# A change to a kernel

A Trainium2 kernel in raw Bass. Each change is traced through the code before it is run; then its result is given, and at the end why.

## The inputs

The reference program's inputs, by name, type and shape:

~~~text
x: float32 [32, 32, 256]
cond_2048: float32 [32, 256]
L0_cond_W_ih: float32 [256, 768]
L0_cond_W_hh: float32 [256, 768]
L0_cond_b_ih: float32 [768]
L0_cond_b_hh: float32 [768]
L0_ffn_w_router: float32 [256, 128]
L0_ffn_w_gate: float32 [256, 1024]
L0_ffn_w_up: float32 [256, 1024]
L0_ffn_w_down: float32 [128, 256]
L0_ffn_amplitudes: float32 [128, 8, 2]
L0_ffn_expert_scale: float32 [128]
L0_ffn_shared_w_gate: float32 [256, 256]
L0_ffn_shared_w_up: float32 [256, 256]
L0_ffn_shared_w_down: float32 [256, 256]
~~~

## The kernel

This version passes the check below. Parts that the changes do not touch are left out, as marked.

~~~python
from contextlib import ExitStack
import concourse.bass as bass
from concourse import mybir
F32 = mybir.dt.float32
F32R = mybir.dt.float32r
BF16 = mybir.dt.bfloat16
ALU = mybir.AluOpType
ACT = mybir.ActivationFunctionType
B, T, D = 32, 32, 256
P = 128
Q = 32
NJ = P // Q
FJ = D // NJ
KB = D // P
TC = P // B
NC = T // TC
E, K, I = 128, 8, 128
TOPK, EPS = 4, 1e-8
UW = 256
NU = K * I // UW + 1
NB = 3
LOWEST, HIGHEST = -3.0e38, 3.0e38
HN, R, Z, IN = 0, FJ, 2 * FJ, 3 * FJ
WARM = 28
def build(nc, x, cond, w_ih, w_hh, b_ih, b_hh, w_router, w_gate, w_up, w_down, amplitudes, expert_scale,
          sw_gate, sw_up, sw_down, out):
    with ExitStack() as ctx:
        def sb(name, shape, dt=F32):
            return ctx.enter_context(nc.sbuf_tensor(name, shape, dt))
        def bank(name):
            return ctx.enter_context(nc.psum_tensor(name, [P, 512], F32))
        def sem(name):
            return ctx.enter_context(nc.semaphore(name))
        whh = sb("whh", [P, KB, 3 * D])
        wih = sb("wih", [P, KB, 3 * D])
# ... lines 36 to 42 left out
        dlo_w = sb("dlo_w", [P, 3, D], F32R)
        bi4 = sb("bi4", [NJ, 3, FJ])
        bh4 = sb("bh4", [NJ, 3, FJ])
        bsum = sb("bsum", [NJ, 3, 4 * FJ])
        bpart = sb("bpart", [NJ, 3, 4 * FJ], BF16)
        bias3 = sb("bias3", [P, 4 * FJ], BF16)
        empty = sb("empty", [P, 2 * P], BF16)
        pick4 = sb("pick4", [NJ, NJ, Q])
        pick = sb("pick", [P, NJ, Q], BF16)
        ident = sb("ident", [P, P])
        amp = sb("amp", [P, K, 2])
        amp2 = sb("amp2", [P, K, 2])
        pk = sb("pk", [P, K])
        psum_k = sb("psum_k", [P, 1])
        prec = sb("prec", [P, 1])
        scale_e = sb("scale_e", [P, 1])
        mix = sb("mix", [P, K])
        xj = sb("xj", [P, T, FJ])
        xT = sb("xT", [P, T, FJ])
        xtok = sb("xtok", [P, NC, D])
        h0 = sb("h0", [P, FJ])
        hT0 = sb("hT0", [P, FJ])
# ... lines 65 to 92 left out
        half = sb("half", [P, 4 * I])
# ... lines 94 to 98 left out
        gates = [bank("gates0"), bank("gates1")]
        unit_bank = [bank(f"unit{n}") for n in range(NB)]
        route = bank("route")
        turned = bank("turned")
        down = bank("down")
        LOGITS, EMT, COEF = slice(0, 2 * E), slice(2 * E, 3 * E), slice(3 * E, 3 * E + K)
        last_turned, last_down = gates[1], gates[0]
        scaled_up = qc[:, 0:2 * UW].rearrange("p (n c) -> p n c", n=2)
        ld_bias = sem("ld_bias")
        ld_wih = [sem(f"ld_wih{s}") for s in range(KB)]
        ld_whh = [sem(f"ld_whh{s}") for s in range(KB)]
        ld_h0 = sem("ld_h0")
        ld_x0 = sem("ld_x0")
        ld_x1 = sem("ld_x1")
        ld_x2 = sem("ld_x2")
        ld_xtok = sem("ld_xtok")
        ld_mix = sem("ld_mix")
        ld_routed = [sem(f"ld_routed{pair}") for pair in range(2)]
        ld_shared = sem("ld_shared")
        ld_router = sem("ld_router")
        ld_down = sem("ld_down")
        zeroed = sem("zeroed")
        const_ready = sem("const_ready")
# ... lines 122 to 124 left out
        tail_mix = sem("tail_mix")
        bias_step = sem("bias_step")
        mix_step = sem("mix_step")
        x_turned = sem("x_turned")
        w_hi = sem("w_hi")
        w_lo = sem("w_lo")
        w_lo_pool = sem("w_lo_pool")
        gates_ready = sem("gates_ready")
# ... lines 133 to 162 left out
        TOPK_STEPS = 7
        MIX_STEPS = 5
        PIECES = [(0, 0), (1, 0), (0, 1), (1, 1), (2, 0), (2, 1), (3, 0), (3, 1), (4, 0), (4, 1)]
        LO_VECTOR = [0, 2, 3, 4, 7]
        LO_POOL = [1, 5, 6, 8, 9]
        LAST = NC - 1
        block = ctx.enter_context(nc.Block())
        def rows(w, s):
            return w.rearrange("(p s) n -> p s n", s=KB)[:, s, :]
        def natural(tile, columns):
            return tile[:, columns].rearrange("p (c s) -> p c s", s=KB)
        def by_block(tile, a):
            return tile[:, :, a].rearrange("p (s c) -> p c s", s=KB)
        def x_due(c, k):
            return [n for n in range(4, NC) if (n - 3, 1) == (c, k)]
        def unit_order(p):
            return list(range(NU)) if p < NC - 1 else [NU - 1] + list(range(NU - 1))
        def load_x(queue, t0, t1, loaded):
            for j in range(NJ):
                queue.dma_start(xj[Q * j:Q * (j + 1), t0:t1, :], x[:, t0:t1, FJ * j:FJ * (j + 1)]).then_inc(loaded, 16)
        @block.sync
        def _(sp):
            for s in range(KB):
                sp.dma_start(wih[:, s, :], rows(w_ih, s)).then_inc(ld_wih[s], 16)
            for s in range(KB):
                sp.dma_start(whh[:, s, 0:D], rows(w_hh, s)[:, 2 * D:3 * D]).then_inc(ld_whh[s], 16)
                sp.dma_start(whh[:, s, D:3 * D], rows(w_hh, s)[:, 0:2 * D]).then_inc(ld_whh[s], 16)
            load_x(sp, TC, 4 * TC, ld_x1)
            sp.dma_start(rraw[:, :, :], w_router.rearrange("(p s) n -> p s n", s=KB)).then_inc(ld_router, 16)
            for pair in range(2):
                cols = slice(2 * UW * pair, 2 * UW * (pair + 1))
                for a, w in enumerate((w_gate, w_up)):
                    sp.dma_start(wraw[:, :, a, cols], w.rearrange("(p s) n -> p s n", s=KB)[:, :, cols])\
                        .then_inc(ld_routed[pair], 16)
            for a, w in enumerate((sw_gate, sw_up)):
                sp.dma_start(wraw[:, :, a, K * I:K * I + 2 * I], w.rearrange("(p s) n -> p s n", s=KB))\
                    .then_inc(ld_shared, 16)
            sp.dma_start(amp[:, :, :], amplitudes).then_inc(ld_mix, 16)
            sp.dma_start(scale_e[:, :], expert_scale.rearrange("(e o) -> e o", o=1)).then_inc(ld_mix, 16)
            load_x(sp, 4 * TC, T, ld_x2)
            sp.dma_start(draw[:, 0, :], w_down).then_inc(ld_down, 16)
            sp.dma_start(draw[:, 1:3, :], sw_down.rearrange("(s p) n -> p s n", p=P)).then_inc(ld_down, 16)
            for t in range(TC):
                sp.dma_start(xtok[Q * t:Q * (t + 1), :, :],
                             x.rearrange("b (c t) d -> t b c d", t=TC)[t]).then_inc(ld_xtok, 16)
            def store(p):
                sp.wait_ge(out_ready, p + 1)
                sp.dma_start(out.rearrange("b (c t) d -> c t b d", t=TC)[p], ot[:, p % 2, :])\
                    .then_inc(stored[p % 2], 16)
            for p in range(NC):
                store(p)
            for parity in range(2):
                sp.wait_ge(stored[parity], 16 * (NC // 2))
        @block.gpsimd
        def _(pool):
            pool.wait_ge(zeroed, 1)
            pool.affine_select(out=pick4[:, :, :], in_=pick4[:, :, :], compare_op=ALU.not_equal, fill=1.0,
                               base=0, pattern=[[-1, NJ], [0, Q]], channel_multiplier=1).then_inc(const_ready, 1)
            pool.wait_ge(zeroed, 3)
            for a in range(3):
                pool.affine_select(out=pick[:, :, :], in_=pick[:, :, :], compare_op=ALU.not_equal, fill=1.0,
                                   base=-Q * a, pattern=[[-1, NJ], [0, Q]], channel_multiplier=1)\
                    .then_inc(const_ready, 1)
                pool.wait_ge(const_ready, 2 + a)
            pool.affine_select(out=ident[:, :], in_=ident[:, :], compare_op=ALU.not_equal, fill=1.0,
                               base=0, pattern=[[-1, P]], channel_multiplier=1).then_inc(const_ready, 1)
            def halves(t):
                c, k = t // TC, t % TC
                pool.wait_ge(hT_ready, t + 2)
                if k == 0 and c >= 2:
                    pool.wait_ge(unit_ready, NU * (c - 1))
                pool.tensor_copy(hThi[:, c % 2, :, k, :], hT[:, c % 2, :, k, :]).then_inc(hThi_ready, 1)
                pool.wait_ge(hThi_ready, t + 1)
                pool.tensor_tensor(hTlo[:, c % 2, :, k, :], hT[:, c % 2, :, k, :],
                                   hThi[:, c % 2, :, k, :].bitcast(F32), ALU.subtract).then_inc(hTlo_ready, 1)
            def scale_basis(p, part):
                if part == 0:
# ... lines 240 to 257 left out
            def lo_piece(i):
                u, s = PIECES[i]
                cols = slice(UW * u, UW * (u + 1))
                pool.wait_ge(w_hi, i + 2)
                pool.tensor_tensor(wlo[:, s, :, cols], wraw[:, s, :, cols], whi[:, s, :, cols].bitcast(F32),
                                   ALU.subtract).then_inc(w_lo_pool, 1)
            def lo_down():
                pool.wait_ge(w_hi, len(PIECES) + 2)
                pool.tensor_tensor(dlo_w[:, :, :], draw[:, :, :], dhi_w[:, :, :].bitcast(F32), ALU.subtract)\
                    .then_inc(w_lo_pool, 1)
# ... lines 268 to 293 left out
            pool.wait_ge(q_ready, NU * LAST + 4)
            pool.tensor_tensor(quarter[:, :], half[:, 0:2 * I], scaled[:, 4 * I:6 * I], ALU.add).then_inc(tail_mix, 1)
        @block.scalar
        def _(act):
            load_x(act, 0, TC, ld_x0)
            for name, dst in ((b_ih, bi4), (b_hh, bh4)):
                act.dma_start(dst[:, :, :], name.rearrange("(g j c) -> j g c", g=3, j=NJ)).then_inc(ld_bias, 16)
            act.dma_start(h0[:, :], cond.rearrange("b (j c) -> j b c", j=NJ)).then_inc(ld_h0, 16)
            def tanh_rz(t):
                act.wait_ge(gates_ready, t + 1)
                act.activation(trz[:, :], gates[t % 2][:, R:R + 2 * FJ], ACT.Tanh, scale=0.5).then_inc(rz_ready, 1)
                act.wait_ge(rz_ready, t + 1)
                act.activation(by_block(sc_mul, 1), natural(trz, slice(FJ, 2 * FJ)), ACT.Copy, bias=0.5, scale=-0.5)\
                    .then_inc(omz_ready, 1)
            def tanh_n(t):
                act.wait_ge(pre_ready, t + 1)
                act.activation(by_block(sc_add, 0), natural(pre, slice(0, FJ)), ACT.Tanh).then_inc(n_ready, 1)
            def hi_router():
                act.wait_ge(ld_router, 16)
                act.activation(wrouter[:, :, 0, :], rraw[:, :, :], ACT.Copy).then_inc(w_hi, 1)
            def hi_pieces(first, end):
                for u, s in PIECES[first:end]:
                    cols = slice(UW * u, UW * (u + 1))
                    act.wait_ge(ld_routed[u // 2] if u < NU - 1 else ld_shared, 16 * 2)
                    act.activation(whi[:, s, :, cols], wraw[:, s, :, cols], ACT.Copy).then_inc(w_hi, 1)
            def hi_down():
                act.wait_ge(ld_down, 32)
                act.activation(dhi_w[:, :, :], draw[:, :, :], ACT.Copy).then_inc(w_hi, 1)
            def tanh_gate(n):
                act.wait_ge(unit_ready, n + 1)
                if n >= 2:
                    act.wait_ge(p1_ready, n - 1)
                act.activation(th[:, n % 2, :], unit_bank[n % NB][:, 0:UW], ACT.Tanh, scale=0.5)\
                    .then_inc(th_ready, 1)
            def softmax_exp(p):
                act.wait_ge(topk_step, TOPK_STEPS * p + 3)
                act.activation(ex[:, :], lx[:, 0:E], ACT.Exp, bias=negmax[:, :], accum_out=exsum[:, :])\
                    .then_inc(ex_ready, 1)
            def copy_emT(p):
                act.wait_ge(emT_turned, p + 1)
                act.activation(emT[:, :], route[:, EMT], ACT.Copy).then_inc(emT_ready, 1)
            def scale_up(u):
# ... lines 336 to 342 left out
                for k in range(2):
                    last = act.activation(scaled_up[:, u % 2, I * k:I * (k + 1)],
                                          unit_bank[n % NB][:, UW + I * k:UW + I * (k + 1)], ACT.Copy,
                                          scale=coef[:, LAST % 2, 2 * u + k:2 * u + k + 1])
                last.then_inc(up_scaled, 1)
            def hi_turned(p, source, parts, step):
                act.wait_ge(turned_ready, step)
                if p >= 2:
                    act.wait_ge(down_ready, p - 1)
                act.activation(dhi[:, p % 2, parts, :], source[:, 0:3 * P].rearrange("p (a b) -> p a b", a=3)[:, parts],
                               ACT.Copy).then_inc(dhi_ready, 1)
            def slot(c, k):
                p = c - 1
                if c == 0:
                    if k == 1:
                        hi_router()
                        hi_pieces(0, 1)
                    if k == 2:
                        hi_pieces(1, 3)
                    if k == 3:
                        hi_pieces(3, 5)
                elif k == 0:
                    if p >= 1:
                        tanh_gate(NU * p - 1)
                    else:
                        hi_pieces(5, 7)
                elif k == 1:
                    softmax_exp(p)
                    tanh_gate(NU * p)
                    if p == 0:
                        hi_pieces(7, 9)
                elif k == 2:
                    tanh_gate(NU * p + 1)
                    copy_emT(p)
                    if p == 0:
                        hi_pieces(9, 10)
                    else:
                        hi_turned(p - 1, turned, slice(0, 3), p)
                elif k == 3:
                    tanh_gate(NU * p + 2)
                    tanh_gate(NU * p + 3)
                    if p == 0:
                        hi_down()
            for c in range(NC):
                for k in range(TC):
                    t = TC * c + k
                    tanh_rz(t)
# ... lines 390 to 402 left out
            hi_turned(LAST, last_turned, slice(0, 1), LAST + 2)
        @block.tensor
        def _(pe):
            def x_part(t):
                g = gates[t % 2]
                if t % TC == 0 and t > 0:
                    pe.wait_ge(x_turned, {1: 2, 2: 2}.get(t // TC, t // TC))
                for j in range(NJ):
                    which, bias = (pick4[:, j, :], bsum[:, 0, :]) if t == 0 else \
                        (pick[0:2 * Q + NJ, j, :], bias3[0:2 * Q + NJ, :])
                    pe.matmul(g[Q * j:Q * (j + 1), 0:4 * FJ], which, bias,
                              start=True, stop=False, skip_group_check=True)
                for s in range(KB):
                    if t == 0:
                        pe.wait_ge(ld_wih[s], 16)
                    for j in range(NJ):
                        pe.matmul(g[Q * j:Q * (j + 1), R:4 * FJ], xT[:, t, B * s:B * (s + 1)],
                                  wih[:, s, :].rearrange("p (g j c) -> p j g c", g=3, j=NJ)[:, j],
                                  start=False, stop=False, skip_group_check=True)
            def h_part(t):
                pe.wait_ge(hT_ready, t + 1)
                g = gates[t % 2]
                for s in range(KB):
                    if t == 0:
                        pe.wait_ge(ld_whh[s], 32)
                    for j in range(NJ):
                        st = hT0[:, B * s:B * (s + 1)] if t == 0 else hT[:, (t - 1) // TC % 2, s, (t - 1) % TC, :]
                        last = pe.matmul(g[Q * j:Q * (j + 1), HN:HN + 3 * FJ], st,
                                         whh[:, s, :].rearrange("p (g j c) -> p j g c", g=3, j=NJ)[:, j],
                                         start=False, stop=(s == KB - 1), skip_group_check=True)
                last.then_inc(gates_ready, 1)
            def three(dst, p, cols, blocks):
                for s in blocks:
                    for n, (st, w) in enumerate(((hThi, whi), (hThi, wlo), (hTlo, whi))):
                        last = pe.matmul(dst, st[:, p % 2, s, :, :].rearrange("p t b -> p (t b)"), w[:, s, :, cols],
                                         start=(s == 0 and n == 0), stop=(s == KB - 1 and n == 2))
                return last
            def logits(p):
                pe.wait_ge(hThi_ready, TC * (p + 1))
                if p == 0:
                    pe.wait_ge(w_lo, 1)
                else:
                    pe.wait_ge(coef_ready, p)
                for s in range(KB):
                    pe.matmul(route[:, LOGITS], hThi[:, p % 2, s, :, :].rearrange("p t b -> p (t b)"),
                              wrouter[:, s, :, :].rearrange("p a e -> p (a e)"),
                              start=(s == 0), stop=False, skip_group_check=True)
                pe.wait_ge(hTlo_ready, TC * (p + 1))
                for s in range(KB):
                    last = pe.matmul(route[:, 0:E], hTlo[:, p % 2, s, :, :].rearrange("p t b -> p (t b)"),
                                     wrouter[:, s, 0, :], start=False, stop=(s == KB - 1), skip_group_check=True)
                last.then_inc(logits_ready, 1)
            def unit(n, blocks):
                p = n // NU
                u = unit_order(p)[n % NU]
                if p == 0:
                    for s in blocks:
                        i = PIECES.index((u, s))
                        if i in LO_VECTOR:
                            pe.wait_ge(w_lo, LO_VECTOR.index(i) + 2)
                        else:
                            pe.wait_ge(w_lo_pool, LO_POOL.index(i) + 1)
                if n >= NB and 0 in blocks:
                    pe.wait_ge(q_ready, n - NB + 1)
                last = three(unit_bank[n % NB][:, :].rearrange("p (g n) -> p g n", g=2), p,
                             slice(UW * u, UW * (u + 1)), blocks)
                if KB - 1 in blocks:
                    last.then_inc(unit_ready, 1)
            def turn_em(p):
                pe.wait_ge(topk_step, TOPK_STEPS * p + 5)
                pe.transpose(route[:, EMT], em[:, :], ident[:, :]).then_inc(emT_turned, 1)
            def coefficients(p):
                if p == 0:
                    pe.wait_ge(mix_step, 6)
                pe.wait_ge(emT_ready, p + 1)
                pe.matmul(route[:, COEF], emT[:, :], mix[:, :], start=True, stop=True).then_inc(coef_psum, 1)
            def turn_hidden(p):
                pe.wait_ge(q_ready, NU * (p + 1))
                pe.wait_ge(pool_mix, MIX_STEPS * (p + 1))
                if p >= 1:
                    pe.wait_ge(dlo_ready, p)
                pe.transpose(turned[:, 0:P], mixed[:, :], ident[:, :])
                pe.transpose(turned[:, P:2 * P], shared[:, p % 2, 0:P], ident[:, :])
                pe.transpose(turned[:, 2 * P:3 * P], shared[:, p % 2, P:2 * P], ident[:, :]).then_inc(turned_ready, 1)
# ... lines 487 to 497 left out
            def last_shared_turned():
                pe.wait_ge(q_ready, NU * LAST + 1)
                for a in range(1, 3):
                    last = pe.transpose(last_turned[:, P * a:P * (a + 1)], shared[:, LAST % 2, P * (a - 1):P * a],
                                        ident[:, :])
                last.then_inc(turned_ready, 1)
            def last_shared_projected():
                pe.wait_ge(dlo_last, 1)
                for a in range(1, 3):
                    for n, (st, w) in enumerate(((dhi, dhi_w), (dhi, dlo_w), (dlo, dhi_w))):
                        pe.matmul(last_down[:, 0:D], st[:, LAST % 2, a, :], w[:, a, :],
                                  start=(a == 1 and n == 0), stop=False, skip_group_check=True)
            def last_mixed_turned():
                pe.wait_ge(tail_mix, 2)
                for n, part in enumerate((quarter[:, 0:I], quarter[:, I:2 * I], q[:, LAST % 2, 6 * I:7 * I],
# ... lines 513 to 515 left out
                    last = pe.matmul(last_turned[:, 0:P], part, ident[:, :], start=(n == 0), stop=(n == 3))
                last.then_inc(turned_ready, 1)
            def last_mixed_projected():
                pe.wait_ge(dhi_ready, LAST + 2)
                for n, (st, w) in enumerate(((dhi, dhi_w), (dhi, dlo_w), (dlo, dhi_w))):
                    if n == 2:
                        pe.wait_ge(dlo_last, 2)
                    last = pe.matmul(last_down[:, 0:D], st[:, LAST % 2, 0, :], w[:, 0, :],
                                     start=False, stop=(n == 2), skip_group_check=True)
                last.then_inc(down_ready, 1)
            def filler(c, k):
                p = c - 1
                if p >= 0:
                    if k == 0:
                        logits(p)
                        unit(NU * p, range(KB))
                        unit(NU * p + 1, [0])
                    if k == 1:
                        unit(NU * p + 1, [1])
                        unit(NU * p + 2, range(KB))
                    if k == 2:
                        turn_em(p)
                        if p >= 1:
                            turn_hidden(p - 1)
                        unit(NU * p + 3, range(KB))
                        coefficients(p)
                    if k == 3:
                        if p >= 1:
                            project(p - 1)
                        unit(NU * p + 4, range(KB))
            pe.wait_ge(empty_ready, 1)
            for _ in range(WARM):
                pe.matmul(route[:, 0:2 * P], empty[:, 0:P], empty[:, :], start=True, stop=True)
            pe.wait_ge(const_ready, 1)
            pe.wait_ge(bias_step, 3)
            pe.wait_ge(x_turned, 1)
            x_part(0)
            pe.wait_ge(const_ready, 5)
            pe.wait_ge(bias_step, 11)
            for c in range(NC):
                for k in range(TC):
                    t = TC * c + k
                    h_part(t)
                    if t + 1 < T:
                        x_part(t + 1)
                    filler(c, k)
            n = NU * LAST
# ... lines 563 to 577 left out
        @block.vector
        def _(dve):
            dve.memset(empty[:, :], 0.0).then_inc(empty_ready, 1)
            for zeros in (pick4, pick):
                dve.memset(zeros[:, :, :], 0.0).then_inc(zeroed, 1)
            dve.memset(ident[:, :], 0.0).then_inc(zeroed, 1)
            dve.memset(bias3[:, :], 0.0).then_inc(zeroed, 1)
            dve.memset(sc_mul[:, :, :], 0.0).then_inc(zeroed, 1)
            dve.memset(lx[:, E:E + TOPK], LOWEST).then_inc(zeroed, 1)
            dve.memset(keys[:, TOPK:8], LOWEST).then_inc(zeroed, 1)
            dve.wait_ge(ld_bias, 32)
            dve.tensor_copy(bsum[:, 0, HN:HN + FJ], bh4[:, 2, :]).then_inc(bias_step, 1)
            dve.tensor_tensor(bsum[:, 0, R:R + 2 * FJ].rearrange("j (g c) -> j g c", g=2),
                              bi4[:, 0:2, :], bh4[:, 0:2, :], ALU.add).then_inc(bias_step, 1)
            dve.tensor_copy(bsum[:, 0, IN:IN + FJ], bi4[:, 2, :]).then_inc(bias_step, 1)
            dve.wait_ge(bias_step, 3)
            dve.wait_ge(zeroed, 7)
            dve.wait_ge(ld_x0, 16 * NJ)
            dve.transpose(xT[:, 0:TC, :].rearrange("p t (s b) -> p t s b", s=KB),
                          xj[:, 0:TC, :].rearrange("p t (c s) -> p t s c", s=KB)).then_inc(x_turned, 1)
            dve.wait_ge(ld_h0, 16)
            dve.transpose(hT0[:, :].rearrange("p (s b) -> p s b", s=KB), h0[:, :].rearrange("p (c s) -> p s c", s=KB)).then_inc(hT_ready, 1)
            dve.tensor_scalar(hhalf[:, :], h0[:, :], 0.5, None, ALU.mult).then_inc(hhalf_ready, 1)
            for a in range(3):
                dve.tensor_copy(bpart[:, a, :], bsum[:, a, :]).then_inc(bias_step, 1)
                dve.wait_ge(bias_step, 4 + 3 * a)
                dve.tensor_copy(bias3[Q * a:Q * a + NJ, :], bpart[:, a, :]).then_inc(bias_step, 1)
                if a < 2:
                    dve.tensor_tensor(bsum[:, a + 1, :], bsum[:, a, :], bpart[:, a, :], ALU.subtract)\
                        .then_inc(bias_step, 1)
                    dve.wait_ge(bias_step, 6 + 3 * a)
            def gru_step(t):
                c, k = t // TC, t % TC
                g = gates[t % 2]
                dve.wait_ge(rz_ready, t + 1)
                dve.scalar_tensor_tensor(out=m[:, :], in0=trz[:, 0:FJ], scalar=1.0, in1=g[:, HN:HN + FJ],
                                         op0=ALU.add, op1=ALU.mult).then_inc(m_ready, 1)
                dve.wait_ge(m_ready, t + 1)
                dve.scalar_tensor_tensor(out=pre[:, :], in0=m[:, :], scalar=0.5, in1=g[:, IN:IN + FJ],
                                         op0=ALU.mult, op1=ALU.add).then_inc(pre_ready, 1)
                dve.wait_ge(hhalf_ready, t + 1)
                dve.scalar_tensor_tensor(out=by_block(sc_add, 1), in0=natural(trz, slice(FJ, 2 * FJ)), scalar=1.0,
                                         in1=natural(hhalf, slice(0, FJ)),
                                         op0=ALU.add, op1=ALU.mult).then_inc(blend_ready, 1)
                dve.wait_ge(blend_ready, t + 1)
                dve.wait_ge(n_ready, t + 1)
                dve.tensor_tensor_scan(sc_out[:, :, :].rearrange("p f a -> p (f a)"),
                                       sc_mul[:, :, :].rearrange("p f a -> p (f a)"),
                                       sc_add[:, :, :].rearrange("p f a -> p (f a)"),
                                       0.0, ALU.mult, ALU.add).then_inc(h_ready, 1)
                dve.wait_ge(h_ready, t + 1)
                if k == 0 and c >= 2:
                    dve.wait_ge(hTlo_ready, TC * (c - 1))
                dve.transpose(hT[:, c % 2, :, k, :], sc_out[:, :, 1]).then_inc(hT_ready, 1)
                dve.tensor_scalar(natural(hhalf, slice(0, FJ)), by_block(sc_out, 1), 0.5, None, ALU.mult).then_inc(hhalf_ready, 1)
            def turn_x(t0, t1, loaded):
                dve.wait_ge(loaded, 16 * NJ)
                dve.transpose(xT[:, t0:t1, :].rearrange("p t (s b) -> p t s b", s=KB),
                              xj[:, t0:t1, :].rearrange("p t (c s) -> p t s c", s=KB)).then_inc(x_turned, 1)
            def lo_router():
                dve.wait_ge(w_hi, 1)
                dve.tensor_tensor(wrouter[:, :, 1, :], rraw[:, :, :],
                                  wrouter[:, :, 0, :].bitcast(F32), ALU.subtract).then_inc(w_lo, 1)
            def lo_piece(i):
                u, s = PIECES[i]
                cols = slice(UW * u, UW * (u + 1))
                dve.wait_ge(w_hi, i + 2)
                dve.tensor_tensor(wlo[:, s, :, cols], wraw[:, s, :, cols], whi[:, s, :, cols].bitcast(F32),
                                  ALU.subtract).then_inc(w_lo, 1)
            def mixing_table(step):
                if step == 0:
# ... lines 649 to 664 left out
            def gated_p1(n):
                dve.wait_ge(th_ready, n + 1)
                if n >= 2:
                    dve.wait_ge(q_ready, n - 1)
                dve.scalar_tensor_tensor(out=p1[:, n % 2, :], in0=th[:, n % 2, :], scalar=1.0,
                                         in1=unit_bank[n % NB][:, 0:UW], op0=ALU.add, op1=ALU.mult)\
                    .then_inc(p1_ready, 1)
# ... lines 672 to 680 left out
            def scaled_q(u):
                n = NU * LAST + 1 + u
                dve.wait_ge(p1_ready, n + 1)
                dve.wait_ge(up_scaled, u + 1)
                dve.tensor_tensor(q[:, LAST % 2, UW * u:UW * (u + 1)], p1[:, n % 2, :], scaled_up[:, u % 2, :],
                                  ALU.mult).then_inc(q_ready, 1)
            def copy_logits(p):
                dve.wait_ge(logits_ready, p + 1)
                dve.tensor_reduce(lx[:, 0:E], route[:, LOGITS].rearrange("p (a e) -> p e a", a=2), mybir.AxisListType.X,
                                  ALU.add).then_inc(lx_ready, 1)
            def topk_max(p):
                dve.wait_ge(lx_ready, p + 1)
                dve.max(v8[:, :], lx[:, 0:E]).then_inc(topk_step, 1)
            def topk_keys(p):
                dve.wait_ge(topk_step, TOPK_STEPS * p + 1)
                dve.tensor_scalar(negmax[:, :], v8[:, 0:1], -1.0, None, ALU.mult).then_inc(topk_step, 1)
                dve.tensor_copy(keys[:, 0:TOPK], v8[:, 0:TOPK]).then_inc(topk_step, 1)
            def topk_mark(p):
                dve.wait_ge(topk_step, TOPK_STEPS * p + 3)
                dve.match_replace(out=marked[:, :], in_to_replace=keys[:, :], in_values=lx[:, :],
                                  imm_value=HIGHEST).then_inc(topk_step, 1)
            def topk_em(p):
                dve.wait_ge(topk_step, TOPK_STEPS * p + 4)
                dve.wait_ge(ex_ready, p + 1)
                dve.scalar_tensor_tensor(out=em[:, :], in0=marked[:, 0:E], scalar=HIGHEST, in1=ex[:, :],
                                         op0=ALU.is_equal, op1=ALU.mult, accum_out=sum4[:, :]).then_inc(topk_step, 1)
            def topk_den(p):
                dve.wait_ge(topk_step, TOPK_STEPS * p + 5)
                dve.scalar_tensor_tensor(out=den[:, :], in0=exsum[:, :], scalar=EPS, in1=sum4[:, :],
                                         op0=ALU.mult, op1=ALU.add).then_inc(topk_step, 1)
            def topk_rec(p):
                dve.wait_ge(topk_step, TOPK_STEPS * p + 6)
                dve.reciprocal(rec[:, :], den[:, :]).then_inc(topk_step, 1)
            def scale_coefficients(p):
                dve.wait_ge(topk_step, TOPK_STEPS * (p + 1))
                dve.wait_ge(coef_psum, p + 1)
                dve.tensor_scalar(coef[:, p % 2, :], route[:, COEF], rec[:, :], 0.5 if p == LAST else 1.0,
                                  ALU.mult, ALU.mult).then_inc(coef_ready, 1)
            def lo_turned(p, source, parts, step):
                dve.wait_ge(dhi_ready, step)
                dve.tensor_tensor(dlo[:, p % 2, parts, :],
                                  source[:, 0:3 * P].rearrange("p (a b) -> p a b", a=3)[:, parts],
                                  dhi[:, p % 2, parts, :].bitcast(F32), ALU.subtract)\
                    .then_inc(dlo_ready if p < LAST else dlo_last, 1)
            def residual(p, source):
                dve.wait_ge(down_ready, p + 1)
                if p == 0:
                    dve.wait_ge(ld_xtok, 16 * TC)
                if p >= 2:
                    dve.wait_ge(stored[p % 2], 16 * (p // 2))
                dve.tensor_tensor(ot[:, p % 2, :], source[:, 0:D], xtok[:, p, :], ALU.add).then_inc(out_ready, 1)
            def slot(c, k):
                p = c - 1
                for n in x_due(c, k):
                    turn_x(TC * n, TC * (n + 1), ld_x2)
                if c == 0:
                    if k == 0:
                        turn_x(TC, 3 * TC, ld_x1)
                    if k == 1:
                        turn_x(3 * TC, 4 * TC, ld_x1)
                        lo_router()
                        lo_piece(0)
                    if k == 2:
                        lo_piece(2)
                    if k == 3:
                        lo_piece(3)
                        lo_piece(4)
                elif k == 0:
                    copy_logits(p)
                    if p == 0:
                        mixing_table(0)
                    topk_max(p)
                    if p == 0:
                        mixing_table(1)
                        mixing_table(2)
                    topk_keys(p)
                    if p >= 1:
                        gated_p1(NU * p - 1)
                    topk_mark(p)
                    if p >= 1:
                        gated_q(NU * p - 1)
                elif k == 1:
                    topk_em(p)
                    if p == 0:
                        mixing_table(3)
                    gated_p1(NU * p)
                    if p == 0:
                        mixing_table(4)
                    topk_den(p)
                    gated_q(NU * p)
                    topk_rec(p)
                    if p == 0:
                        mixing_table(5)
                        lo_piece(7)
                elif k == 2:
                    gated_p1(NU * p + 1)
                    if p >= 1:
                        lo_turned(p - 1, turned, slice(0, 3), p)
                    gated_q(NU * p + 1)
                    scale_coefficients(p)
                elif k == 3:
                    gated_p1(NU * p + 2)
                    gated_p1(NU * p + 3)
                    gated_q(NU * p + 2)
                    gated_q(NU * p + 3)
                    if 1 <= p < LAST - 1:
                        residual(p - 1, down)
# ... lines 788 to 815 left out
_INS = ['x', 'cond_2048', 'L0_cond_W_ih', 'L0_cond_W_hh', 'L0_cond_b_ih', 'L0_cond_b_hh', 'L0_ffn_w_router',
        'L0_ffn_w_gate', 'L0_ffn_w_up', 'L0_ffn_w_down', 'L0_ffn_amplitudes', 'L0_ffn_expert_scale',
        'L0_ffn_shared_w_gate', 'L0_ffn_shared_w_up', 'L0_ffn_shared_w_down']
_OUT = ((B, T, D), 'float32')
def kernel(**inputs):
# ... lines 821 to 826 left out
    for name in _INS:
        a = _np.ascontiguousarray(inputs[name])
        arrays[f"in_{name}_dram"] = a
        args.append(nc.dram_tensor(f"in_{name}_dram", a.shape, _mybir.dt.from_np(a.dtype), kind="ExternalInput").ap())
    shape, dtype = _OUT
    out = nc.dram_tensor("out_0_dram", shape, _mybir.dt.from_np(_np.dtype(dtype)), kind="ExternalOutput").ap()
# ... lines 833 to 836 left out
~~~

## The check

Each version is built for the chip and then run in the instruction-level simulator with its race detector on. The run must end, and the outputs must be finite and agree with the reference within bounds. A version can fail by a data race, a semaphore race, a deadlock, NaN or inf, wrong values, a read of memory that it has not written, or a refusal by the build. The simulator fills memory that was never written with NaN and refuses most reads of bytes that still belong to an earlier tile.

## Change 1, to the kernel above

~~~diff
--- before.py
+++ after.py
@@ -22,6 +22,10 @@
 LOWEST, HIGHEST = -3.0e38, 3.0e38
 HN, R, Z, IN = 0, FJ, 2 * FJ, 3 * FJ
 WARM = 28
+EARLY = [4, 5, 6, 8, 12, 13, 16, 20, 24, 28]
+BEFORE_FIRST = 2
+EARLY_AFTER = [1, 2, 2, 3]
+NE = len(EARLY)
 def build(nc, x, cond, w_ih, w_hh, b_ih, b_hh, w_router, w_gate, w_up, w_down, amplitudes, expert_scale,
           sw_gate, sw_up, sw_down, out):
     with ExitStack() as ctx:
@@ -43,12 +47,11 @@
         dlo_w = sb("dlo_w", [P, 3, D], F32R)
         bi4 = sb("bi4", [NJ, 3, FJ])
         bh4 = sb("bh4", [NJ, 3, FJ])
-        bsum = sb("bsum", [NJ, 3, 4 * FJ])
-        bpart = sb("bpart", [NJ, 3, 4 * FJ], BF16)
-        bias3 = sb("bias3", [P, 4 * FJ], BF16)
+        bsum = sb("bsum", [NJ, 4 * FJ])
+        bias = sb("bias", [P, 4 * FJ])
+        early = sb("early", [P, NE, 4 * FJ])
         empty = sb("empty", [P, 2 * P], BF16)
         pick4 = sb("pick4", [NJ, NJ, Q])
-        pick = sb("pick", [P, NJ, Q], BF16)
         ident = sb("ident", [P, P])
         amp = sb("amp", [P, K, 2])
         amp2 = sb("amp2", [P, K, 2])
@@ -57,8 +60,7 @@
         prec = sb("prec", [P, 1])
         scale_e = sb("scale_e", [P, 1])
         mix = sb("mix", [P, K])
-        xj = sb("xj", [P, T, FJ])
-        xT = sb("xT", [P, T, FJ])
+        xT = sb("xT", [P, NC, KB, TC * B])
         xtok = sb("xtok", [P, NC, D])
         h0 = sb("h0", [P, FJ])
         hT0 = sb("hT0", [P, FJ])
@@ -103,15 +105,13 @@
         down = bank("down")
         LOGITS, EMT, COEF = slice(0, 2 * E), slice(2 * E, 3 * E), slice(3 * E, 3 * E + K)
         last_turned, last_down = gates[1], gates[0]
+        early_bank = unit_bank + [turned, down]
         scaled_up = qc[:, 0:2 * UW].rearrange("p (n c) -> p n c", n=2)
         ld_bias = sem("ld_bias")
         ld_wih = [sem(f"ld_wih{s}") for s in range(KB)]
         ld_whh = [sem(f"ld_whh{s}") for s in range(KB)]
         ld_h0 = sem("ld_h0")
-        ld_x0 = sem("ld_x0")
-        ld_x1 = sem("ld_x1")
-        ld_x2 = sem("ld_x2")
-        ld_xtok = sem("ld_xtok")
+        ld_xtok = [sem(f"ld_xtok{c}") for c in range(NC)]
         ld_mix = sem("ld_mix")
         ld_routed = [sem(f"ld_routed{pair}") for pair in range(2)]
         ld_shared = sem("ld_shared")
@@ -125,7 +125,15 @@
         tail_mix = sem("tail_mix")
         bias_step = sem("bias_step")
         mix_step = sem("mix_step")
+        x_raised = sem("x_raised")
         x_turned = sem("x_turned")
+        x_pair_turned = sem("x_pair_turned")
+        bias_raised = sem("bias_raised")
+        bias_ready = sem("bias_ready")
+        early_raised = sem("early_raised")
+        early_ready = sem("early_ready")
+        early_hn = sem("early_hn")
+        gates_loaded = sem("gates_loaded")
         w_hi = sem("w_hi")
         w_lo = sem("w_lo")
         w_lo_pool = sem("w_lo_pool")
@@ -173,13 +181,12 @@
             return tile[:, columns].rearrange("p (c s) -> p c s", s=KB)
         def by_block(tile, a):
             return tile[:, :, a].rearrange("p (s c) -> p c s", s=KB)
-        def x_due(c, k):
-            return [n for n in range(4, NC) if (n - 3, 1) == (c, k)]
         def unit_order(p):
             return list(range(NU)) if p < NC - 1 else [NU - 1] + list(range(NU - 1))
-        def load_x(queue, t0, t1, loaded):
-            for j in range(NJ):
-                queue.dma_start(xj[Q * j:Q * (j + 1), t0:t1, :], x[:, t0:t1, FJ * j:FJ * (j + 1)]).then_inc(loaded, 16)
+        def load_x(queue, c):
+            queue.dma_start(xtok[:, c, :], x.rearrange("b (c t) d -> c t b d", t=TC)[c]).then_inc(ld_xtok[c], 16)
+        def x_block(t, s):
+            return xT[:, t // TC, s, B * (t % TC):B * (t % TC + 1)]
         @block.sync
         def _(sp):
             for s in range(KB):
@@ -187,7 +194,8 @@
             for s in range(KB):
                 sp.dma_start(whh[:, s, 0:D], rows(w_hh, s)[:, 2 * D:3 * D]).then_inc(ld_whh[s], 16)
                 sp.dma_start(whh[:, s, D:3 * D], rows(w_hh, s)[:, 0:2 * D]).then_inc(ld_whh[s], 16)
-            load_x(sp, TC, 4 * TC, ld_x1)
+            for c in range(2, NC):
+                load_x(sp, c)
             sp.dma_start(rraw[:, :, :], w_router.rearrange("(p s) n -> p s n", s=KB)).then_inc(ld_router, 16)
             for pair in range(2):
                 cols = slice(2 * UW * pair, 2 * UW * (pair + 1))
@@ -199,12 +207,8 @@
                     .then_inc(ld_shared, 16)
             sp.dma_start(amp[:, :, :], amplitudes).then_inc(ld_mix, 16)
             sp.dma_start(scale_e[:, :], expert_scale.rearrange("(e o) -> e o", o=1)).then_inc(ld_mix, 16)
-            load_x(sp, 4 * TC, T, ld_x2)
             sp.dma_start(draw[:, 0, :], w_down).then_inc(ld_down, 16)
             sp.dma_start(draw[:, 1:3, :], sw_down.rearrange("(s p) n -> p s n", p=P)).then_inc(ld_down, 16)
-            for t in range(TC):
-                sp.dma_start(xtok[Q * t:Q * (t + 1), :, :],
-                             x.rearrange("b (c t) d -> t b c d", t=TC)[t]).then_inc(ld_xtok, 16)
             def store(p):
                 sp.wait_ge(out_ready, p + 1)
                 sp.dma_start(out.rearrange("b (c t) d -> c t b d", t=TC)[p], ot[:, p % 2, :])\
@@ -215,17 +219,15 @@
                 sp.wait_ge(stored[parity], 16 * (NC // 2))
         @block.gpsimd
         def _(pool):
-            pool.wait_ge(zeroed, 1)
+            pool.wait_ge(zeroed, 2)
             pool.affine_select(out=pick4[:, :, :], in_=pick4[:, :, :], compare_op=ALU.not_equal, fill=1.0,
                                base=0, pattern=[[-1, NJ], [0, Q]], channel_multiplier=1).then_inc(const_ready, 1)
-            pool.wait_ge(zeroed, 3)
-            for a in range(3):
-                pool.affine_select(out=pick[:, :, :], in_=pick[:, :, :], compare_op=ALU.not_equal, fill=1.0,
-                                   base=-Q * a, pattern=[[-1, NJ], [0, Q]], channel_multiplier=1)\
-                    .then_inc(const_ready, 1)
-                pool.wait_ge(const_ready, 2 + a)
             pool.affine_select(out=ident[:, :], in_=ident[:, :], compare_op=ALU.not_equal, fill=1.0,
                                base=0, pattern=[[-1, P]], channel_multiplier=1).then_inc(const_ready, 1)
+            pool.wait_ge(bias_ready, 1)
+            pool.tensor_copy(early[:, :, HN:HN + FJ],
+                             bias[:, HN:HN + FJ].rearrange("p (o c) -> p o c", o=1).to_broadcast([P, NE, FJ]))\
+                .then_inc(early_hn, 1)
             def halves(t):
                 c, k = t // TC, t % TC
                 pool.wait_ge(hT_ready, t + 2)
@@ -295,10 +297,27 @@
             pool.tensor_tensor(quarter[:, :], half[:, 0:2 * I], scaled[:, 4 * I:6 * I], ALU.add).then_inc(tail_mix, 1)
         @block.scalar
         def _(act):
-            load_x(act, 0, TC, ld_x0)
+            load_x(act, 0)
             for name, dst in ((b_ih, bi4), (b_hh, bh4)):
                 act.dma_start(dst[:, :, :], name.rearrange("(g j c) -> j g c", g=3, j=NJ)).then_inc(ld_bias, 16)
+            load_x(act, 1)
             act.dma_start(h0[:, :], cond.rearrange("b (j c) -> j b c", j=NJ)).then_inc(ld_h0, 16)
+            def keep_bias():
+                act.wait_ge(bias_raised, 1)
+                act.activation(bias[:, :], down[:, 0:4 * FJ], ACT.Copy).then_inc(bias_ready, 1)
+            def load_gates(t):
+                if t == 2:
+                    act.wait_ge(bias_ready, 1)
+                if t == EARLY[0]:
+                    act.wait_ge(early_hn, 1)
+                if t in EARLY:
+                    act.wait_ge(early_ready, EARLY.index(t) + 1)
+                act.activation(gates[t % 2][:, 0:4 * FJ], early[:, EARLY.index(t), :] if t in EARLY else bias[:, :],
+                               ACT.Copy).then_inc(gates_loaded, 1)
+            def keep_x_pair(c):
+                act.wait_ge(x_raised, c + 2)
+                act.activation(xT[:, c:c + 2, :, :].rearrange("p c s n -> p (c s n)"), route[:, 0:4 * P], ACT.Copy)\
+                    .then_inc(x_pair_turned, 1)
             def tanh_rz(t):
                 act.wait_ge(gates_ready, t + 1)
                 act.activation(trz[:, :], gates[t % 2][:, R:R + 2 * FJ], ACT.Tanh, scale=0.5).then_inc(rz_ready, 1)
@@ -353,7 +372,11 @@
                                ACT.Copy).then_inc(dhi_ready, 1)
             def slot(c, k):
                 p = c - 1
+                if TC * c + k + 2 < T:
+                    load_gates(TC * c + k + 2)
                 if c == 0:
+                    if k < 3:
+                        keep_x_pair(2 * k + 2)
                     if k == 1:
                         hi_router()
                         hi_pieces(0, 1)
@@ -383,6 +406,7 @@
                     tanh_gate(NU * p + 3)
                     if p == 0:
                         hi_down()
+            keep_bias()
             for c in range(NC):
                 for k in range(TC):
                     t = TC * c + k
@@ -403,24 +427,52 @@
             hi_turned(LAST, last_turned, slice(0, 1), LAST + 2)
         @block.tensor
         def _(pe):
+            def spread_bias(dst):
+                for j in range(NJ):
+                    last = pe.matmul(dst[Q * j:Q * (j + 1), 0:4 * FJ], pick4[:, j, :], bsum[:, :],
+                                     start=True, stop=True, skip_group_check=True)
+                return last
+            def turn_x(c, half):
+                pe.wait_ge(ld_xtok[c], 16)
+                for s in range(KB):
+                    last = pe.transpose(route[:, 2 * P * half + P * s:2 * P * half + P * (s + 1)],
+                                        xtok[:, c, :].rearrange("p (f s) -> p s f", s=KB)[:, s, :], ident[:, :])
+                last.then_inc(x_raised, 1)
+            def wait_x(t):
+                if t // TC < 2:
+                    pe.wait_ge(x_turned, t // TC + 1)
+                else:
+                    pe.wait_ge(x_pair_turned, t // TC // 2)
             def x_part(t):
                 g = gates[t % 2]
-                if t % TC == 0 and t > 0:
-                    pe.wait_ge(x_turned, {1: 2, 2: 2}.get(t // TC, t // TC))
-                for j in range(NJ):
-                    which, bias = (pick4[:, j, :], bsum[:, 0, :]) if t == 0 else \
-                        (pick[0:2 * Q + NJ, j, :], bias3[0:2 * Q + NJ, :])
-                    pe.matmul(g[Q * j:Q * (j + 1), 0:4 * FJ], which, bias,
-                              start=True, stop=False, skip_group_check=True)
+                if t < 2 or t % TC == 0 or t - 1 in EARLY:
+                    wait_x(t)
+                if t >= 2:
+                    pe.wait_ge(gates_loaded, t - 1)
                 for s in range(KB):
                     if t == 0:
                         pe.wait_ge(ld_wih[s], 16)
                     for j in range(NJ):
-                        pe.matmul(g[Q * j:Q * (j + 1), R:4 * FJ], xT[:, t, B * s:B * (s + 1)],
+                        pe.matmul(g[Q * j:Q * (j + 1), R:4 * FJ], x_block(t, s),
                                   wih[:, s, :].rearrange("p (g j c) -> p j g c", g=3, j=NJ)[:, j],
                                   start=False, stop=False, skip_group_check=True)
+            def early_x_part(n):
+                dst = early_bank[n % len(early_bank)]
+                wait_x(EARLY[n])
+                if n == 0:
+                    pe.wait_ge(bias_ready, 1)
+                if n >= len(early_bank):
+                    pe.wait_ge(early_ready, n - len(early_bank) + 1)
+                for s in range(KB):
+                    for j in range(NJ):
+                        last = pe.matmul(dst[Q * j:Q * (j + 1), R:4 * FJ], x_block(EARLY[n], s),
+                                         wih[:, s, :].rearrange("p (g j c) -> p j g c", g=3, j=NJ)[:, j],
+                                         start=(s == 0), stop=(s == KB - 1), skip_group_check=True)
+                last.then_inc(early_raised, 1)
             def h_part(t):
                 pe.wait_ge(hT_ready, t + 1)
+                if t in EARLY:
+                    pe.wait_ge(gates_loaded, t - 1)
                 g = gates[t % 2]
                 for s in range(KB):
                     if t == 0:
@@ -525,7 +577,20 @@
                 last.then_inc(down_ready, 1)
             def filler(c, k):
                 p = c - 1
+                if p < 0:
+                    first = BEFORE_FIRST + sum(EARLY_AFTER[:k])
+                    for n in range(first, first + EARLY_AFTER[k]):
+                        early_x_part(n)
+                    if k < 3:
+                        if k == 0:
+                            pe.wait_ge(x_turned, 2)
+                        else:
+                            pe.wait_ge(x_pair_turned, k)
+                        turn_x(2 * k + 2, 0)
+                        turn_x(2 * k + 3, 1)
                 if p >= 0:
+                    if k == 0 and p == 0:
+                        pe.wait_ge(early_ready, NE)
                     if k == 0:
                         logits(p)
                         unit(NU * p, range(KB))
@@ -546,17 +611,23 @@
             pe.wait_ge(empty_ready, 1)
             for _ in range(WARM):
                 pe.matmul(route[:, 0:2 * P], empty[:, 0:P], empty[:, :], start=True, stop=True)
-            pe.wait_ge(const_ready, 1)
+            pe.wait_ge(const_ready, 2)
             pe.wait_ge(bias_step, 3)
-            pe.wait_ge(x_turned, 1)
+            for dst in (down, gates[0], gates[1]):
+                last = spread_bias(dst)
+                if dst is down:
+                    last.then_inc(bias_raised, 1)
+            turn_x(0, 0)
+            turn_x(1, 1)
             x_part(0)
-            pe.wait_ge(const_ready, 5)
-            pe.wait_ge(bias_step, 11)
+            x_part(1)
+            for n in range(BEFORE_FIRST):
+                early_x_part(n)
             for c in range(NC):
                 for k in range(TC):
                     t = TC * c + k
                     h_part(t)
-                    if t + 1 < T:
+                    if 1 <= t < T - 1 and t + 1 not in EARLY:
                         x_part(t + 1)
                     filler(c, k)
             n = NU * LAST
@@ -578,34 +649,35 @@
         @block.vector
         def _(dve):
             dve.memset(empty[:, :], 0.0).then_inc(empty_ready, 1)
-            for zeros in (pick4, pick):
-                dve.memset(zeros[:, :, :], 0.0).then_inc(zeroed, 1)
+            dve.memset(pick4[:, :, :], 0.0).then_inc(zeroed, 1)
             dve.memset(ident[:, :], 0.0).then_inc(zeroed, 1)
-            dve.memset(bias3[:, :], 0.0).then_inc(zeroed, 1)
             dve.memset(sc_mul[:, :, :], 0.0).then_inc(zeroed, 1)
             dve.memset(lx[:, E:E + TOPK], LOWEST).then_inc(zeroed, 1)
             dve.memset(keys[:, TOPK:8], LOWEST).then_inc(zeroed, 1)
             dve.wait_ge(ld_bias, 32)
-            dve.tensor_copy(bsum[:, 0, HN:HN + FJ], bh4[:, 2, :]).then_inc(bias_step, 1)
-            dve.tensor_tensor(bsum[:, 0, R:R + 2 * FJ].rearrange("j (g c) -> j g c", g=2),
+            dve.tensor_copy(bsum[:, HN:HN + FJ], bh4[:, 2, :]).then_inc(bias_step, 1)
+            dve.tensor_tensor(bsum[:, R:R + 2 * FJ].rearrange("j (g c) -> j g c", g=2),
                               bi4[:, 0:2, :], bh4[:, 0:2, :], ALU.add).then_inc(bias_step, 1)
-            dve.tensor_copy(bsum[:, 0, IN:IN + FJ], bi4[:, 2, :]).then_inc(bias_step, 1)
+            dve.tensor_copy(bsum[:, IN:IN + FJ], bi4[:, 2, :]).then_inc(bias_step, 1)
             dve.wait_ge(bias_step, 3)
-            dve.wait_ge(zeroed, 7)
-            dve.wait_ge(ld_x0, 16 * NJ)
-            dve.transpose(xT[:, 0:TC, :].rearrange("p t (s b) -> p t s b", s=KB),
-                          xj[:, 0:TC, :].rearrange("p t (c s) -> p t s c", s=KB)).then_inc(x_turned, 1)
+            dve.wait_ge(zeroed, 5)
+            def keep_x(c):
+                dve.wait_ge(x_raised, c + 1)
+                dve.tensor_copy(xT[:, c, :, :].rearrange("p s n -> p (s n)"), route[:, 2 * P * c:2 * P * (c + 1)])\
+                    .then_inc(x_turned, 1)
+            def keep_early(n):
+                dve.wait_ge(early_raised, n + 1)
+                if n == 0:
+                    dve.wait_ge(bias_ready, 1)
+                dve.tensor_tensor(early[:, n, R:4 * FJ], early_bank[n % len(early_bank)][:, R:4 * FJ],
+                                  bias[:, R:4 * FJ], ALU.add).then_inc(early_ready, 1)
+            keep_x(0)
+            keep_x(1)
             dve.wait_ge(ld_h0, 16)
             dve.transpose(hT0[:, :].rearrange("p (s b) -> p s b", s=KB), h0[:, :].rearrange("p (c s) -> p s c", s=KB)).then_inc(hT_ready, 1)
             dve.tensor_scalar(hhalf[:, :], h0[:, :], 0.5, None, ALU.mult).then_inc(hhalf_ready, 1)
-            for a in range(3):
-                dve.tensor_copy(bpart[:, a, :], bsum[:, a, :]).then_inc(bias_step, 1)
-                dve.wait_ge(bias_step, 4 + 3 * a)
-                dve.tensor_copy(bias3[Q * a:Q * a + NJ, :], bpart[:, a, :]).then_inc(bias_step, 1)
-                if a < 2:
-                    dve.tensor_tensor(bsum[:, a + 1, :], bsum[:, a, :], bpart[:, a, :], ALU.subtract)\
-                        .then_inc(bias_step, 1)
-                    dve.wait_ge(bias_step, 6 + 3 * a)
+            for n in range(BEFORE_FIRST):
+                keep_early(n)
             def gru_step(t):
                 c, k = t // TC, t % TC
                 g = gates[t % 2]
@@ -630,10 +702,6 @@
                     dve.wait_ge(hTlo_ready, TC * (c - 1))
                 dve.transpose(hT[:, c % 2, :, k, :], sc_out[:, :, 1]).then_inc(hT_ready, 1)
                 dve.tensor_scalar(natural(hhalf, slice(0, FJ)), by_block(sc_out, 1), 0.5, None, ALU.mult).then_inc(hhalf_ready, 1)
-            def turn_x(t0, t1, loaded):
-                dve.wait_ge(loaded, 16 * NJ)
-                dve.transpose(xT[:, t0:t1, :].rearrange("p t (s b) -> p t s b", s=KB),
-                              xj[:, t0:t1, :].rearrange("p t (c s) -> p t s c", s=KB)).then_inc(x_turned, 1)
             def lo_router():
                 dve.wait_ge(w_hi, 1)
                 dve.tensor_tensor(wrouter[:, :, 1, :], rraw[:, :, :],
@@ -724,20 +792,17 @@
                     .then_inc(dlo_ready if p < LAST else dlo_last, 1)
             def residual(p, source):
                 dve.wait_ge(down_ready, p + 1)
-                if p == 0:
-                    dve.wait_ge(ld_xtok, 16 * TC)
+                dve.wait_ge(ld_xtok[p], 16)
                 if p >= 2:
                     dve.wait_ge(stored[p % 2], 16 * (p // 2))
                 dve.tensor_tensor(ot[:, p % 2, :], source[:, 0:D], xtok[:, p, :], ALU.add).then_inc(out_ready, 1)
             def slot(c, k):
                 p = c - 1
-                for n in x_due(c, k):
-                    turn_x(TC * n, TC * (n + 1), ld_x2)
                 if c == 0:
-                    if k == 0:
-                        turn_x(TC, 3 * TC, ld_x1)
+                    first = BEFORE_FIRST + sum(EARLY_AFTER[:k])
+                    for n in range(first, first + EARLY_AFTER[k]):
+                        keep_early(n)
                     if k == 1:
-                        turn_x(3 * TC, 4 * TC, ld_x1)
                         lo_router()
                         lo_piece(0)
                     if k == 2:
~~~

### Trace

1. The hunks in the diff's order.
- Constants: EARLY holds 10 steps, BEFORE_FIRST=2, EARLY_AFTER sums to 8, NE=10.
- SBUF: `bsum` becomes [4,256]; `bpart`, `bias3`, `pick` and `xj` go; `bias` and `early` arrive; `xT` is [P,8,2,128].
- PSUM: `early_bank` aliases unit0..2, turned and down.
- Semaphores: `ld_x0..2` go; `ld_xtok` becomes eight; x_raised, x_pair_turned, bias_raised, bias_ready, early_raised, early_ready, early_hn and gates_loaded arrive.
- Helpers: `load_x` fills `xtok[:, c, :]`; `x_block` slices xT.
- SP: x chunks 2..7 are loaded; the old x loads go.
- Pool: waits for zeroed 2, loses the pick loop, gains a broadcast copy into early HN.
- ACT: chunks 0 and 1 are loaded; keep_bias, load_gates and keep_x_pair are added.
- PE: spread_bias, turn_x (bank route), wait_x and early_x_part; x_part loses its bias matmul; h_part gains a wait; filler and prologue change.
- DVE: keep_x and keep_early; the bias split and x transposes go; residual waits per chunk.

2. Space and removed names. Removed per partition: xj 8192 B, two thirds of bsum 2048, bpart 1536, bias3 512, pick 256. Added: bias 1024 and early 10240. xT stays 8192. The total shrinks by 1280 B. The zeroed increments are now pick4, ident, sc_mul, lx, keys = 5, which matches `dve.wait_ge(zeroed, 5)`. Pool needs pick4 and ident, the first two, and waits for 2. const_ready reaches 2, matching PE's wait.

3. Is xT laid out as before? xtok partition is 32*(t%4)+b. The transpose of `"p (f s) -> p s f"` at s gives partition f, column token, holding feature 2f+s. `rows` gives weight row 2p+s. `x_block` takes 32 columns at B*(t%4). The mapping agrees. The destination is fp32 in PSUM with fp32 input, 128 columns each, so four blocks fill route's 512 columns exactly. ident is complete by const_ready 2.

4. Do the gates accumulate onto ACT-written data correctly? spread_bias writes gates0 and gates1, columns 0:256, with start=True on every quadrant, so all those bits are set. The Trainium skill's PSUM page says ScalarE writes neither set nor clear the bits. No later start=True touches the gates before the tail, in the printed lines. So each start=False matmul adds onto loaded bias or early data. For t=0 and 1 the bias comes from spread_bias itself.

5. gates_loaded counts. load_gates(2) is increment 1; x_part(2) waits for 1. load_gates(31) is increment 30; x_part(31) waits for 30. h_part(4) waits for 3, the increment by load_gates(4). The loop skips x_part for EARLY steps, and the early row already holds x and bias. May ACT overwrite gates[t%2] while DVE reads it? `tanh_n(t)` waits for pre_ready t+1, after both DVE reads; its call's place relative to slot is in left-out lines, so that point stays open.

6. Early parts. n=0,1 (t=4,5) go to unit0, unit1 before the loop; k=0: n=2; k=1: n=3,4; k=2: n=5,6; k=3: n=7,8,9. n=5 reuses unit0 and waits for early_ready 1; n=9 reuses down and waits for early_ready 5. n=4 first writes down, which ACT's keep_bias read; `pe.wait_ge(bias_ready, 1)` at n=0 closes that. DVE reads one whole bank while PE moves to another. filler(1,0) waits for early_ready 10 before units. Each start=(s==0) matmul covers its own quadrant and all needed columns.

7. Reads of early and xT. HN is written by Pool after bias_ready; ACT waits for early_hn at t=4. R:256 is written by keep_early(n), covered by early_ready n+1. xT chunks 2,3 need x_pair_turned 1: t=8 gives 8//4//2=1. t=24 gives 3, which keep_x_pair(6) supplies at ACT slot 2. x_part(7) follows 6 in EARLY and waits for x_turned 2. x_part(9), (14), (17), (21), (25), (29) wait likewise. Nothing is read unwritten.

8. Could the start deadlock? PE spreads bias after bias_step 3, which needs only ld_bias. ACT's keep_bias gets bias_raised from the first spread. DVE waits for x_raised 1 and 2 from turn_x(0), turn_x(1), and neither needs anything later. ACT slot 0 waits for x_raised 4; PE gives it in filler(0,0), which waits for x_turned 2, done. At k=1 PE waits for x_pair_turned 1, from ACT slot 0. No cycle appears.

9. Route bank, pair stage. `turn_x(2 * k + 2, 0)` and the next write both halves; keep_x_pair waits for x_raised c+2 = 4, 6, 8, so ACT reads only when both halves are finished, and PE waits for x_turned 2 or x_pair_turned k before it writes again. Before logits(0), early_x_part(8) has already waited for x_pair_turned 3. The bank is handed over whole at every trip.

10. Route bank, first stage. Is it handed over whole there too? PE runs
`turn_x(0, 0)`
`turn_x(1, 1)`
The first puts x_raised to 1 after writing route columns 0:256. DVE's keep_x(0) does `dve.wait_ge(x_raised, c + 1)`, here 1, and reads `route[:, 2 * P * c:2 * P * (c + 1)]` = columns 0:256. PE's only wait before writing columns 256:512 is `pe.wait_ge(ld_xtok[c], 16)` with c=1, a DMA count. x_part(0)'s wait for x_turned comes after both turns. The columns are disjoint, but the bank is one 2 KiB bank and both accesses span all 128 partitions.

11. Does anything else order keep_x(0) against turn_x(1, 1)? DVE does not wait for x_raised 2 until keep_x(1), after the read. PE does not wait for x_turned between the two turns. ld_xtok[1] comes from ACT's queue and depends on neither. The PSUM page of the Trainium skill says a TensorE write and a VectorE read in one bank and quadrant at once raise PSUM_COLLISION even at disjoint columns, and that banks must be guarded by bank and quadrant. The pair is unordered. Whether they overlap in time depends on when chunk 1 lands; if it is in by then, PE goes straight from the first turn into the second while DVE reads.

12. Remaining: residual waits for `ld_xtok[p]`, 16, one DMA per chunk. bias reads by DVE and ACT follow bias_ready. `early_hn`'s Pool operands are SBUF only.

13. Weighing. The arithmetic, counts and waits close elsewhere. The one fault is in the prologue: VectorE's keep_x(0) read of route and TensorE's turn_x(1, 1) write of the same bank have no order between them. The forecast is a PSUM bank conflict reported as a data race; the remaining doubt is whether it is reported for disjoint columns on this schedule.

Verdict before the run: it fails with a data race (chance of passing: 22 in 100).

### Result

The version failed with a data race.

~~~text
PsumBankConflict: PSUM bank conflict (core 0): DVE READ(route) and the earlier PE WRITE(route) both use PSUM bank 5, partitions 0-31, and nothing orders them: the earlier instruction is PE instruction #44 and engine DVE is only synchronized with PE instructions through #42.
Prior Instruction I-852 :  PE Matmult out=[dt.float32@route_set+384:[[512, 128], [1, 128]]] in=[dt.float32@ident_set:[[128, 128], [1, 128]], dt.float32@xtok_set+257:[[2048, 128], [2, 128]]] start_tensor_calc=True stop_tensor_calc=True is_transpose=True tile_size=(128, 128) tile_position=(0, 0)  update:S[x_raised]++1
Current Instruction I-2008 : DVE TensorCopy wait:S[x_raised]>=1 out=[dt.float32@xT_set:[[2048, 128], [1, 256]]] in=[dt.float32@route_set:[[512, 128], [1, 256]]]  update:S[x_turned]++1
  F
~~~

## Trying a fix

Steps 10 and 11 found it. PE #44 is the second transpose of `turn_x(1, 1)` (`route_set+384`, `xtok_set+257`); I-2008 is `keep_x(0)`, synchronized only through #42, the end of `turn_x(0, 0)`. PE must wait for x_turned 1 between the turns, leaving chunk 0 independent of chunk 1.

~~~diff
--- before.py
+++ after.py
@@ -619,4 +619,5 @@
                     last.then_inc(bias_raised, 1)
             turn_x(0, 0)
+            pe.wait_ge(x_turned, 1)
             turn_x(1, 1)
             x_part(0)
~~~

The read of route by `keep_x(0)` now ends before the first write of `turn_x(1, 1)`, and `keep_x(1)` reads only after x_raised 2. No cycle arises: `keep_x(0)` needs nothing beyond the first turn. No count or space changes. The remaining risk is a second fault behind this early one, mainly where gates are loaded by ACT, since the order of its `slot` and `tanh_n` is left out. Chance of passing: 83 in 100.

The patched version passed the check.

The run confirms that one wait on x_turned 1 removes the conflict and that no second fault stood behind it in this check; the patched version was not run on a chip. The patch cures the fault. It gives up the overlap of the second turn with the copy of chunk 0, which one bank could not allow. Letting both `keep_x` calls wait for x_raised 2 would be another place to mend; that version was not run.

## Why change 1 failed

The Trainium skill's PSUM page decides the case: TensorE and VectorE need an order per bank and quadrant, even for disjoint columns. Before the change DVE turned x itself, from `xj` in SBUF to `xT` in SBUF, so this handover through PSUM did not exist.

A run on a chip would be harmed whenever the two overlap in time: it would raise `PSUM_COLLISION`, end with status 1004, and the colliding read would mostly return wrong data. No such run was made here.

The trace in hindsight. The forecast was right. Steps 10 and 11 decided it, and the message names their pair. The result settles the doubt of step 13: disjoint columns in one bank are reported. Step 5 left open, on left-out lines, where `tanh_n` stands relative to `slot`; the failing run's message does not touch that, though the patched version, with the same `load_gates`, passed the check.

To carry over. Accesses of two engines to one PSUM bank in the same 32-partition quadrant need an order, and disjoint columns do not replace it. So when PE fills a bank in two column halves with an increment after each, check that another engine's access let through by the first increment ends before PE writes the second half, or waits for the second increment.
